# A change to a kernel

A Trainium2 kernel in raw Bass. Each change is traced through the code before it is run; then its result is given, and at the end why.

## The inputs

From the reference program:

~~~python
kernel_name = 'mk_gnn_preln_d2_gnn_r8_4a5d30'
~~~

The reference program's inputs, by name, type and shape:

~~~text
x: float32 [6250, 256]
src: int32 [106250]
dst: int32 [106250]
edge_attr_4: float32 [106250, 4]
edge_attr_8: float32 [106250, 8]
node_vec1: float32 [6250, 1]
L0_gnn_W_sc0: float32 [64, 64]
L0_gnn_W_sc1: float32 [64, 64]
L0_gnn_W_lin1_0: float32 [64, 64]
L0_gnn_W_lin1_1: float32 [64, 64]
L0_gnn_fc_w0: float32 [8, 64]
L0_gnn_fc_w1: float32 [64, 256]
L0_gnn_W_lin2_0: float32 [128, 64]
L0_gnn_W_lin2_1: float32 [128, 64]
L1_gnn_W0: float32 [256, 256]
L1_gnn_al0: float32 [4, 64]
L1_gnn_ar0: float32 [4, 64]
L1_gnn_b0: float32 [256]
L1_gnn_W1: float32 [256, 256]
L1_gnn_al1: float32 [4, 64]
L1_gnn_ar1: float32 [4, 64]
L1_gnn_b1: float32 [256]
~~~

## The kernel

This version passes the check below. Parts that the changes do not touch are left out, as marked.

~~~python
from contextlib import ExitStack
import concourse.bass as bass
from concourse import mybir
F32 = mybir.dt.float32
I32 = mybir.dt.int32
ACT = mybir.ActivationFunctionType
ALU = mybir.AluOpType
AX = mybir.AxisListType
P = 128
N = 6250
E = 106250
D = 256
MUL = 64
HEADS = 4
HF = D // HEADS
NBAS = 8
RN = 64
G = 8
# ... lines 19 to 23 left out
NB = 4
TW = NW // NB
PB = 2 * P
# ... lines 27 to 30 left out
QV = 3
VP = -(-(NG + NC // TW + 12) // QV)
VT = QV * VP
QT = VT // 4
REAL = NPB - 1
MIN_QUADS, MAX_QUADS = -(-NG // 4), -(-(NG + N // TW) // 4)
TR = G * HEADS
LANES = HEADS * (G + 1)
SCRATCH = 9476
ZW = D + 2 * HEADS
# ... lines 41 to 76 left out
    m.first = sb("first", [P, NG, NB + 1])
# ... lines 78 to 109 left out
def load_rest(eng, m, last_quad):
    first = eng.value_load(m.tab[0:1, bass.ds(last_quad + (3 * VT + 1 + QT), 1)], min_val=0, max_val=REAL - 1)
    lead = eng.value_load(m.tab[0:1, bass.ds(last_quad + (3 * VT + 1 + 2 * QT), 1)], min_val=1, max_val=MAX_QUADS)
    return first, lead
# ... lines 114 to 126 left out
def front_stage(nc, m):
    io = m.io
    V = nc.vector
    with ExitStack() as ctx:
# ... lines 131 to 144 left out
        b.rows = [part(P, PAIRS) for _ in range(ROW_SLOTS)]
# ... lines 146 to 182 left out
        ps_rows, ps_first = ps("rows"), ps("first")
# ... lines 184 to 188 left out
        (s_bn, s_mv, s_sd, s_rs, s_nm, s_rz, s_h, s_h_pool, s_pT, s_hT, s_pO, s_rows, s_skip) = [
            sem(n) for n in ("bn", "mv", "sd", "rs", "nm", "rz", "h", "h_pool", "pT", "hT", "pO", "rows", "skip")]
# ... lines 191 to 199 left out
        def _(sp):
# ... lines 201 to 207 left out
            def first_layer():
                sp.wait_ge(s_zero, 1)
                for c in range(2):
                    for half in range(2):
                        rows = slice(half * MUL, half * MUL + MUL)
                        at = half * MUL
# ... lines 214 to 272 left out
            def store(n):
                sp.wait_ge(s_rows, 2 * n + 2)
                r = n % ROW_SLOTS
                sp.dma_start(pairs_of(m.h_rows, n), b.rows[r]).then_inc(st_rows[r], 16)
# ... lines 277 to 302 left out
        def _(pool):
# ... lines 304 to 312 left out
            def lanes():
# ... lines 314 to 330 left out
                half = m.fac_mask[:, 0:2]
# ... lines 332 to 342 left out
            def heads():
                nc.gpsimd.memset(head_of, 0.0).then_inc(s_heads, 1)
                pool.wait_ge(s_heads, 1)
                for half in range(2):
                    for c in range(2):
                        at = c * HEADS + 2 * c + half
                        ins = nc.gpsimd.memset(head_of[half * MUL:half * MUL + MUL, at:at + 1], 1.0)
                    ins.then_inc(s_heads, 1)
                    pool.wait_ge(s_heads, half + 2)
            def attention():
                pool.wait_ge(s_w, 16 * WEIGHTS)
                nc.gpsimd.tensor_tensor(
# ... lines 355 to 357 left out
                    ALU.mult).then_inc(s_sel, 1)
            def zero(n):
                nc.gpsimd.memset(m.nodes[:, n * 4 * PB:(n + 1) * 4 * PB], 0.0)
            def hidden(n):
# ... lines 362 to 364 left out
                nc.gpsimd.tensor_scalar(b.nm[r], b.mv[r][:, 0:1], -1.0, None, ALU.mult).then_inc(s_nm, 1)
# ... lines 366 to 389 left out
        def _(pe):
# ... lines 391 to 399 left out
            def first_places():
                pe.wait_ge(s_dve, FIRST_DONE)
                nc.tensor.matmul(ps_first[:, 0:NB * NG], ones_lhs, first_f, start=True, stop=True).then_inc(s_first, 1)
# ... lines 403 to 417 left out
            def att_terms(l):
# ... lines 419 to 421 left out
                for o in range(2):
                    for c in range(2):
                        at = (2 * l + o) * 2 * HEADS
# ... lines 425 to 428 left out
            def transposes(n):
                h = tile(b.h[n % 2])
                for t in range(2):
                    pe.wait_ge(s_h if t == 0 else s_h_pool, n + 1)
                    for c in range(2):
                        ins = nc.tensor.transpose(pT[n % 2][:, c * PB + t * P:c * PB + (t + 1) * P],
                                                  h[:, t, c * P:(c + 1) * P], m.ident[:])
                ins.then_inc(s_pT, 1)
# ... lines 437 to 464 left out
        def _(dve):
# ... lines 466 to 481 left out
            def scales(n):
                r = n % 4
                dve.wait_ge(s_sd, n + 1)
                V.reciprocal(b.rs[r], b.sd[r]).then_inc(s_rs, 1)
                dve.wait_ge(s_rs, n + 1)
                z = m.nvec[:, NT + 4 * n:NT + 4 * n + 4].rearrange("p (k t) -> p k t", k=2)
                V.tensor_tensor(b.rz[r].rearrange("p (k t) -> p k t", k=2), z,
                                b.rs[r].rearrange("p (o t) -> p o t", o=1).broadcast_to([P, 2, 2]), ALU.mult).then_inc(s_rz, 1)
            def skip(n, t):
# ... lines 491 to 495 left out
                V.scalar_tensor_tensor(
                    sk[:, t, MUL:D].rearrange("p (v c) -> p v c", c=3),
                    pO[n % 2][t][:, D + MUL:2 * D].rearrange("p (c v) -> p v c", c=3), zc,
                    sk[:, t, MUL:D].rearrange("p (v c) -> p v c", c=3), ALU.mult, ALU.add).then_inc(s_skip, 1)
# ... lines 500 to 541 left out
            def table():
                dve.wait_ge(s_bc, 1)
                cnt, group, base, width, at, low, neg = [step[:, k * QV:(k + 1) * QV] for k in range(7)]
                both = step[:, 2 * QV:4 * QV].rearrange("v (k q) -> v k q", k=2)
                over_q = [VP, QV, NG]
                over_kq = [VP, 2, QV, NG]
                h = hit.rearrange("v (q g) -> v q g", q=QV)
                h2 = hit2.rearrange("v (k q g) -> v k q g", k=2, q=QV)
                done(V.tensor_tensor(h, ps_rows[0:VP, 0:NG].rearrange("v (o g) -> v o g", o=1).broadcast_to(over_q),
                                     vcol.rearrange("v (q o) -> v q o", o=1).broadcast_to(over_q), ALU.is_le))
                done(V.tensor_reduce(cnt, h, AX.X, ALU.add))
                done(V.tensor_scalar(group, cnt, -1.0, None, ALU.add))
                done(V.tensor_tensor(h, gcols.rearrange("v (o g) -> v o g", o=1).broadcast_to(over_q),
                                     group.rearrange("v (q o) -> v q o", o=1).broadcast_to(over_q), ALU.is_equal))
                done(V.tensor_tensor(h2, hit.rearrange("v (o q g) -> v o q g", o=1, q=QV).broadcast_to(over_kq),
                                     ps_rows[0:VP, NG:3 * NG].rearrange("v (k o g) -> v k o g", k=2, o=1).broadcast_to(over_kq),
                                     ALU.mult))
                done(V.tensor_reduce(both, h2, AX.X, ALU.add))
                done(V.tensor_tensor(at, vcol, width, ALU.mult))
                done(V.tensor_tensor(at, at, base, ALU.add))
                done(V.tensor_scalar(low, at, float(SPARE), None, ALU.min))
                V.tensor_copy(step_i[:, 0:QV], group)
                V.tensor_scalar(neg, low, -1.0, None, ALU.mult)
                V.tensor_scalar(step_i[:, 2 * QV:3 * QV], width, float(NW), float(NW), ALU.is_lt, ALU.mult)
                done(V.tensor_copy(step_i[:, QV:2 * QV], low))
                marks["table"] = count[0]
            def edge_flags():
                dve.wait_ge(s_dstrows, 32)
                dve.wait_ge(s_iota, 2)
                at = flags[:, 0:G * (P + 1)].rearrange("g (k j) -> g k j", k=G)
# ... lines 572 to 589 left out
            def block_places():
                dve.wait_ge(s_tabback, 64)
                block_of, first, lead = [m.tab[:, 3 * VT + 1 + k * QT:3 * VT + 1 + (k + 1) * QT] for k in range(3)]
# ... lines 593 to 636 left out
        def _(act):
# ... lines 638 to 650 left out
            def copy_hT(n):
                act.wait_ge(s_pT, n + 1)
                if n >= 2:
                    act.wait_ge(s_pO, 2 * (n - 1))
                nc.scalar.copy(b.hT[n % 2], pT[n % 2][:]).then_inc(s_hT, 1)
            def rows(n, t):
                r = n % ROW_SLOTS
                act.wait_ge(s_skip, 2 * n + t + 1)
                if t == 0 and n >= ROW_SLOTS:
                    act.wait_ge(st_rows[r], 16 * (n // ROW_SLOTS))
                zs = b.rz[n % 4][:, t:t + 1]
                nc.scalar.activation(tile(b.rows[r])[:, t, :], pO[n % 2][t][:, 0:D], ACT.Copy, scale=zs).then_inc(s_rows, 1)
            def edge_places():
                act.wait_ge(s_first, 1)
                nc.scalar.copy(m.first[:, :, 0:NB], ps_first[:, 0:NB * NG].rearrange("p (g j) -> p g j", j=NB))
                for j in range(NB):
                    at = slice(j * TW, (j + 1) * TW)
# ... lines 668 to 674 left out
            def att_weights(l):
                act.wait_ge(s_att, l + 1)
                at = 2 * l * 2 * HEADS
                nc.scalar.copy(m.wz[l][:, :, D:ZW],
                               ps_rows[:, at:at + 4 * HEADS].rearrange("p (c j) -> p c j", c=2)).then_inc(s_att_out, 1)
# ... lines 680 to 709 left out
def stage_places(nc, act, m, v, g, staged, columns, staged_ready):
    first = load_columns(act, m, v)
# ... lines 712 to 715 left out
    nc.scalar.copy(columns, m.pick_cols[:, bass.ds(first, NW)]).then_inc(staged_ready, 1)
# ... lines 717 to 721 left out
def one_hot(hot, k):
    at = ((k % 2) * NB + k // 2) * TW
    return hot[:, at:at + TW]
def conv_stage(nc, m):
    V = nc.vector
    UNIT = 4
    BLOCKS = 8
    with ExitStack() as ctx:
# ... lines 730 to 755 left out
        node = Mem()
        node.y = nodes_part(4 * PB, 1)[0]
        node.h = node.y[:, 0:2 * D]
        node.x = nodes_part(2 * D, 1)[0]
        node.hT = part(2 * PB, slots=1)[0]
        node.rows = part(2 * ZW, slots=1)[0]
        node.zero = part(1, slots=1)[0]
        node.stat, node.mv, node.sd, node.rs, node.nm = [part(w, slots=1)[0] for w in (12, 4, 2, 2, 2)]
# ... lines 764 to 768 left out
        second = Mem()
        second.y = msg[0][:, 0:4 * PB]
        second.h = second.y[:, 0:2 * D]
        second.x, second.hT, second.rows = xg[0][:, 0:2 * D], xg[1][:, 0:2 * PB], xg[2][:, 0:2 * ZW]
        second.stat, second.mv, second.sd, second.rs, second.nm = [
            xg[3][:, at:at + w] for at, w in ((0, 12), (12, 4), (16, 2), (18, 2), (20, 2))]
        node.ps, second.ps = ps_node, ps_hid
        node.tables, second.tables = [[bank, ps_w[q].rearrange("p k c f -> p (k c f)")[:, 0:2 * D]]
                                      for q, bank in enumerate((ps_node[:, :], ps_hid[:, :]))]
        ea8_in = sem("ea8_in")
        st_places = [sem(f"st_places{u}") for u in range(2)]
        x_in, y_in, s_pX, s_x1, s_bn, s_mv, s_sd, s_rs, s_nm, s_h, s_pT, s_hT, s_pZ, s_rows, st_x1, st_hT, st_rows, dve_go = [
            sem("node_" + n) for n in ("x_in", "y", "pX", "x1", "bn", "mv", "sd", "rs", "nm", "h", "pT", "hT", "pZ", "rows",
# ... lines 782 to 791 left out
        def _(sp):
# ... lines 793 to 803 left out
            def load_second_x(n, k):
                sp.wait_ge(y_in, k)
                sp.dma_start(tile(second.x), rows_of(m.x_skip, n)).then_inc(x_in, 16)
            def store_x1(n, k, b=node):
                sp.wait_ge(s_x1, k + 1)
                sp.dma_start(rows_of(m.x1_rows, n), tile(b.x)).then_inc(st_x1, 16)
            def store_hT(n, k, b=node):
                sp.wait_ge(s_hT, k + 1)
                sp.dma_start(m.hT[0][bass.ds(n, 1), :, :].rearrange("o p n -> (o p) n"), b.hT).then_inc(st_hT, 16)
            def store_rows(n, k, b=node):
                sp.wait_ge(s_rows, k * 2 + 4)
                sp.dma_start(rows_of(m.z_rows[0], n), tile(b.rows, ZW)).then_inc(st_rows, 16)
            slot = Mem()
            def step(quad, r, ahead):
# ... lines 818 to 822 left out
                if ahead >= 2:
                    sp.wait_ge(hid_ps, v + 2)
                    load(v + 2)
                if r == 1:
                    store_x1(slot.n, quad)
                if r == 2:
                    store_hT(slot.n, quad)
                if r == 3:
                    store_rows(slot.n, quad)
# ... lines 832 to 838 left out
            first, lead = load_rest(sp, m, last_quad)
            sp.wait_ge(ea8_in, last_quad * 64 + 64).then_inc(sp_done, 1)
            for st in st_places:
                sp.wait_ge(st, last_quad * 32 + 48).then_inc(sp_done, 1)
            with sp.Fori(first, REAL, 2) as n:
# ... lines 844 to 852 stand in the diff
        def _(act):
            last_quad = load_last_quad(act, m)
            def stage(v, r):
                g = stage_sources(nc, act, m, v, idx[r], idx_ready)
                stage_places(nc, act, m, v, g, staged[r], columns[r], staged_ready)
# ... lines 858 to 860 left out
            def silu(v, u):
                act.wait_ge(hid_ps, v + 1)
                nc.scalar.activation(hidT[u], ps_hid[:, :], ACT.Silu, scale=NBAS ** -0.5).then_inc(hid_ready, 1)
# ... lines 864 to 867 left out
            def hidden_state(k, b=node):
                act.wait_ge(s_nm, k + 1)
                for t in range(2):
                    ins = nc.scalar.activation(tile(b.h)[:, t, :], tile(b.x)[:, t, :], ACT.Relu,
                                               bias=b.nm[:, t:t + 1], scale=b.rs[:, t:t + 1])
                ins.then_inc(s_h, 1)
            def copy_hT(k, b=node):
                act.wait_ge(s_pT, k + 2)
                if b is node:
                    act.wait_ge(st_hT, k * 16 + 16)
                nc.scalar.copy(b.hT, b.ps[:, :]).then_inc(s_hT, 1)
            def rows(k, t):
                act.wait_ge(s_pZ, k * 2 + (t + 1))
                if t == 0:
                    act.wait_ge(st_rows, k * 16 + 16)
                nc.scalar.copy(node.rows[:, t * ZW:(t + 1) * ZW], ps_node[:, 0:ZW]).then_inc(s_rows, 1)
            def last_rows(k, t, b):
                act.wait_ge(s_pZ, k * 2 + (t + 1))
                if t == 0 and b is node:
                    act.wait_ge(st_rows, k * 16 + 16)
                nc.scalar.copy(b.rows[:, t * ZW:(t + 1) * ZW], b.tables[t][:, 0:ZW]).then_inc(s_rows, 1)
            def step(quad, r, ahead):
                v = quad * 4 + r
                if r == 2:
                    hidden_state(quad)
                if ahead >= 1:
                    silu(v + 1, (r + 1) % 2)
                act.wait_ge(unit_summed, v * 2 + 4)
                nc.scalar.copy(sums, ps_part[:, :]).then_inc(sums_ready, 1)
                if r == 1:
                    deviation_of(quad)
                if r == 2:
                    copy_hT(quad)
                if r == 3:
                    rows(quad, 1)
                if ahead >= 4:
                    stage(v + 4, r)
                if r == 2:
                    rows(quad, 0)
            for r in range(4):
                stage(r, r)
            silu(0, 0)
            all_steps(act, last_quad, step)
            first, lead = load_rest(act, m, last_quad)
# ... lines 912 to 924 stand in the diff
        def _(pool):
            last_quad = load_last_quad(pool, m)
            def step(quad, r, ahead):
                v = quad * 4 + r
                pool.wait_ge(idx_ready, v + 1).then_inc(pool_go, 1)
# ... lines 930 to 939 left out
        def _(pe):
# ... lines 941 to 944 left out
            def weights(v, u, q):
# ... lines 946 to 948 left out
                for a in range(2):
                    for half in range(2):
                        rows = slice(half * RN, half * RN + RN)
                        col = (2 * a + q) * P
                        ins = nc.tensor.matmul(ps_w[q][:, 2 * half + a, :, :].rearrange("p k f -> p (k f)"),
                                               hidT[u][rows, col:col + P], m.fc1[rows, :], start=True, stop=True)
                ins.then_inc(w_ready, 1)
            def tile_sums(v, u, q):
                pe.wait_ge(msg_ready, v * 2 + (q + 1 + UNIT))
                if q == 0:
                    pe.wait_ge(hots_ready, v + 1)
                    pe.wait_ge(sums_ready, v + 1)
                for c in range(4):
                    for j in range(NB):
                        blocks = msg[q][:, j * BLOCKS * MUL:(j + 1) * BLOCKS * MUL].rearrange("p (b f) -> p b f", b=BLOCKS)
                        out = ps_part[j * TW:(j + 1) * TW, :].rearrange("p (b f) -> p b f", b=BLOCKS)
                        at = ((q * NB + j) * 4 + c) * TW
                        if c == 0:
                            here, these = out[:, 1:BLOCKS:2, :], blocks[:, 0:4, :]
                        else:
                            here, these = out[:, 0:2 * c + 1:2 * c, :], blocks[:, 3 + c:8:4 - c, :]
                        ins = nc.tensor.matmul(here, hots[u][:, at:at + TW], these,
                                               start=(q == 0 and c == 0), stop=(q == 1), skip_group_check=True)
                ins.then_inc(unit_summed, 1)
            def window_sums(v, u):
                pe.wait_ge(sums_ready, v + 2)
# ... lines 975 to 991 left out
            def transposes(k, b=node):
                h = tile(b.h)
                pe.wait_ge(s_h, k + 2)
                for c in range(2):
                    for t in range(2):
                        ins = nc.tensor.transpose(b.ps[:, c * PB + t * P:c * PB + (t + 1) * P],
                                                  h[:, t, c * P:(c + 1) * P], m.ident[:])
                ins.then_inc(s_pT, 1)
            def table(k, t):
                pe.wait_ge(s_hT, k + 1)
                if t == 1:
                    pe.wait_ge(s_rows, k * 2 + 3)
                for c in range(2):
                    ins = nc.tensor.matmul(ps_node[:, 0:ZW], node.hT[:, c * PB + t * P:c * PB + (t + 1) * P],
                                           m.wz[0][:, c, :], start=(c == 0), stop=(c == 1))
                ins.then_inc(s_pZ, 1)
            def last_table(k, t, b):
                pe.wait_ge(s_hT, k + 1)
                for c in range(2):
                    ins = nc.tensor.matmul(b.tables[t][:, 0:ZW], b.hT[:, c * PB + t * P:c * PB + (t + 1) * P],
                                           m.wz[0][:, c, :], start=(c == 0), stop=(c == 1))
                ins.then_inc(s_pZ, 1)
            def step(quad, r, ahead):
                v = quad * 4 + r
                u = r % 2
                tile_sums(v, u, 0)
                if ahead >= 1:
# ... lines 1019 to 1022 left out
                if r == 3:
                    table(quad, 1)
                tile_sums(v, u, 1)
                if ahead >= 1:
# ... lines 1027 to 1030 left out
                if r == 2:
                    table(quad, 0)
            pe.sem_inc(summed, 1)
            pe.sem_inc(sums_ready, 1)
            pe.sem_inc(unit_summed, 2)
            pe.sem_inc(s_rows, 2)
            hidden(0)
            weights(0, 0, 0)
            weights(0, 0, 1)
            all_steps(pe, last_quad, step)
            first, lead = load_rest(pe, m, last_quad)
            with pe.Fori(first, REAL, 2) as n:
# ... lines 1043 to 1054 stand in the diff
            def products(v, r, q, gathered):
                u = (2 * r + q) % 4
                x = xg[u].rearrange("p (i b f) -> p i b f", i=UNIT, b=4)
                out = msg[q].rearrange("p (i b f) -> p i b f", i=UNIT, b=BLOCKS)
                w = ps_w[q]
                dve.wait_ge(unit_summed, v * 2 + (q + 1))
                dve.wait_ge(w_ready, v * 2 + (q + 1))
                dve.wait_ge(got[u], gathered)
                V.tensor_tensor(out[:, :, 0:8:7, :], w[:, :, 0:2, :], x[:, :, 0:1, :].broadcast_to([P, UNIT, 2, MUL]), ALU.mult)
                for k in range(2):
                    ins = V.tensor_tensor(out[:, :, 1 + 3 * k:4 + 3 * k, :], w[:, :, 2 + k:3 + k, :].broadcast_to([P, UNIT, 3, MUL]),
                                          x[:, :, 1:4, :], ALU.mult)
                ins.then_inc(msg_ready, 1)
            def one_hots(v, r, stored):
                u = r % 2
                dve.wait_ge(staged_ready, v + 1)
                if stored is not None:
                    dve.wait_ge(st_places[u], stored)
                tiles = staged[r][:, 0:G].rearrange("p (j t) -> p j t", j=NB)
                beyond = staged[r][:, G:G + NB].rearrange("p (j o) -> p j o", o=1)
                V.tensor_tensor(rel.rearrange("p (q j) -> p j q", j=NB), tiles, beyond.broadcast_to([P, NB, 2]), ALU.subtract
                                ).then_inc(rel_ready, 1)
                V.tensor_tensor(selT[u].rearrange("p (j n) -> p j n", j=NB),
                                m.drop[:, :].rearrange("p (o n) -> p o n", o=1).broadcast_to([P, NB, TW]),
                                beyond.broadcast_to([P, NB, TW]), ALU.is_equal)
                dve.wait_ge(rel_ready, v + 1)
                V.tensor_tensor(hot[u].rearrange("p (k n) -> p k n", k=G),
                                m.cols[:, :].rearrange("p (o n) -> p o n", o=1).broadcast_to([P, G, TW]),
                                rel.rearrange("p (k o) -> p k o", o=1).broadcast_to([P, G, TW]), ALU.is_equal
                                ).then_inc(hot_ready, 1)
            def node_picks(v, r):
                V.tensor_scalar(pick[r % 2], columns[r], staged[r][:, G + NB:STAGED], None, ALU.is_equal).then_inc(pick_ready, 1)
            def scaled_one_hots(v, r):
# ... lines 1088 to 1090 left out
                for k in range(0, G, few):
                    ins = V.tensor_tensor(
                        hots[r % 2].rearrange("p (k c n) -> p k c n", k=G, c=4)[:, k:k + few],
                        hot[r % 2].rearrange("p (k o n) -> p k o n", k=G, o=1)[:, k:k + few].broadcast_to([P, few, 4, TW]),
                        harmonics[r].rearrange("p (k c o) -> p k c o", k=G, o=1)[:, k:k + few].broadcast_to([P, few, 4, TW]),
# ... lines 1096 to 1103 left out
            def take_sums(n, k, windows, b=node):
# ... lines 1105 to 1107 left out
                at = node_cols[:, :, bass.ds(n * PB, PB)]
                V.tensor_copy(chunks(b.y, 4), at).then_inc(y_in, 1)
            def clear_sums(n, k):
                at = node_cols[:, :, bass.ds(n * PB, PB)]
# ... lines 1112 to 1134 left out
            def scales(k, b=node):
                dve.wait_ge(s_sd, k + 1)
                V.reciprocal(b.rs, b.sd).then_inc(s_rs, 1)
                dve.wait_ge(s_rs, k + 1)
                mean = b.mv.rearrange("p (t k) -> p t k", k=2)[:, :, 0]
                V.scalar_tensor_tensor(b.nm, mean, -1.0, b.rs, ALU.mult, ALU.mult).then_inc(s_nm, 1)
            slot = Mem()
            def step(quad, r, ahead):
# ... lines 1143 to 1147 left out
                if ahead >= 1:
                    one_hots(v + 1, (r + 1) % 4, quad * 32 + (r + 1) // 2 * 16 + 16)
                if r == 2:
                    scales(quad)
                add_window(v - 1)
                if ahead >= 1:
# ... lines 1154 to 1160 left out
                if ahead >= 1:
                    scaled_one_hots(v + 1, (r + 1) % 4)
            V.memset(node.zero, 0.0)
            dve.sem_inc(s_pT, 1)
            dve.sem_inc(msg_ready, UNIT)
            V.memset(ps_sum[:], 0.0).then_inc(added, 1)
            one_hots(0, 0, None)
# ... lines 1168 to 1175 stand in the diff
                take_sums(n + 1, k + 1, last_quad * 4 + 6, second)
# ... lines 1177 to 1184 stand in the diff
    with ExitStack() as ctx:
        def sem(name):
            return m.sems.enter_context(nc.semaphore(f"ge{layer}_" + name))
        def sb(name, shape, dt=F32):
            return ctx.enter_context(nc.sbuf_tensor(f"ge{layer}_" + name, shape, dt))
        def ps(name, shape):
            return ctx.enter_context(nc.psum_tensor(f"ge{layer}_" + name, shape, F32))
# ... lines 1192 to 1202 left out
        zg = [part(G * ZW) for r in range(4)]
# ... lines 1204 to 1208 left out
        er4 = scratch(NB * HEADS)
# ... lines 1210 to 1219 left out
        node = Mem()
        node.x, node.h, node.hT, node.skip = [part(2 * PB) for _ in range(4)]
        node.rows = part(2 * ZW)
        node.den = part(PB, HEADS)
        node.zero = part(1)
# ... lines 1225 to 1229 left out
        ps_node = ps("node", [P, 512])
# ... lines 1231 to 1233 left out
        second = Mem()
        second.x, second.h, second.hT, second.skip = [zg[0][:, i * 2 * PB:(i + 1) * 2 * PB] for i in range(4)]
        second.rows = zg[1][:, 0:2 * ZW]
        second.den = zg[1][0:HEADS, 2 * ZW:2 * ZW + PB]
        node.ps, second.ps = ps_node, ps_er
        node.tables, second.tables = [ps_node, ps_hotT], [ps_er, ps_runs]
# ... lines 1240 to 1247 left out
        (x_in, skip_in, s_max, s_den, s_pR, s_t, s_v, s_neg, s_ex, s_em, s_hT, s_pT, s_pZ, s_rows, st_hT, st_rows) = [
            sem("node_" + n) for n in ("x_in", "skip_in", "max", "den", "pR", "t", "v", "neg", "ex", "em", "hT", "pT", "pZ",
                                       "rows", "st_hT", "st_rows")]
        ROWS = 2 if layer == 0 else 1
        er_in = [sem(f"er_in{r}") for r in range(4)]
        rec_in = [sem(f"places_in{r}") for r in range(4)]
        seg_in = [sem(f"seg_in{u}") for u in range(2)]
# ... lines 1255 to 1265 stand in the diff
            return a.rearrange("p (h e) -> p e h", h=HEADS)[:, 0:G, :]
        def numerators(r):
            return zg[r].rearrange("p (k w) -> p k w", w=ZW)[:, :, D:D + HEADS]
        def head_rows(r, k, h):
            at = k * ZW + h * HF
            return zg[r][:, at:at + HF]
        @block.sync
        def _(sp):
            last_quad = load_last_quad(sp, m)
            def load_er(v, r):
                base = load_base(sp, m, v)
                sp.dma_start(erw[r], m.z_rows[layer][bass.ds(base, NW), D + HEADS:ZW]).then_inc(er_in[r], 16)
# ... lines 1278 to 1283 left out
            def load_x(n, k):
                sp.wait_ge(s_hT, k + 1)
                sp.dma_start(node.x, m.hT[layer][bass.ds(n, 1), :, :].rearrange("o p n -> (o p) n")).then_inc(x_in, 16)
# ... lines 1287 to 1289 left out
            def load_second(n, k):
                sp.wait_ge(s_den, k)
                sp.dma_start(second.x, m.hT[layer][bass.ds(n, 1), :, :].rearrange("o p n -> (o p) n")).then_inc(x_in, 16)
                if layer == 1:
                    sp.dma_start(tile(second.skip), rows_of(m.x1_rows, n)).then_inc(skip_in, 16)
            def store_hT(n, k, b=node):
                sp.wait_ge(s_hT, k + 2)
                sp.dma_start(m.hT[1][bass.ds(n, 1), :, :].rearrange("o p n -> (o p) n"), b.hT).then_inc(st_hT, 16)
            def store_rows(n, k, b=node):
                sp.wait_ge(s_rows, k * ROWS + 2 * ROWS)
                if layer == 0:
                    sp.dma_start(rows_of(m.z_rows[1], n), tile(b.rows, ZW)).then_inc(st_rows, 16)
                else:
                    sp.dma_start(rows_of(m.io["out"], n), tile(b.rows)).then_inc(st_rows, 16)
# ... lines 1304 to 1310 left out
            def step(quad, r, ahead):
# ... lines 1312 to 1323 left out
                if ahead >= 2:
                    sp.wait_ge(diff_ready, v + 1)
# ... lines 1326 to 1335 left out
            first, lead = load_rest(sp, m, last_quad)
# ... lines 1337 to 1341 left out
            with sp.Fori(first, REAL, 2) as n:
# ... lines 1343 to 1350 left out
                for st in (st_hT, st_rows) if layer == 0 else (st_rows,):
                    sp.wait_ge(st, k * 16 + 48).then_inc(sp_done, 1)
        @block.scalar
        def _(act):
# ... lines 1355 to 1358 left out
            def exponential(k, b=node):
                act.wait_ge(s_v, k + 1)
                nc.scalar.activation(b.h, b.x, ACT.Relu, scale=-1.0).then_inc(s_neg, 1)
                act.wait_ge(s_neg, k + 1)
                nc.scalar.activation(b.h, b.h, ACT.Exp, scale=-1.0).then_inc(s_ex, 1)
                act.wait_ge(s_ex, k + 1)
                nc.scalar.activation(b.ps[:, :], b.h, ACT.Copy, bias=-1.0).then_inc(s_em, 1)
            def rows(k, t):
                act.wait_ge(s_pZ, k * 2 + (t + 1))
                if t == 0:
                    act.wait_ge(st_rows, k * 16 + 16)
                nc.scalar.copy(node.rows[:, t * ZW:(t + 1) * ZW], ps_node[:, 0:ZW]).then_inc(s_rows, 1)
            def last_rows(k, t, b):
                act.wait_ge(s_pZ, k * 2 + (t + 1))
                if t == 0 and b is node:
                    act.wait_ge(st_rows, k * 16 + 16)
                nc.scalar.copy(b.rows[:, t * ZW:(t + 1) * ZW], b.tables[t][:, 0:ZW]).then_inc(s_rows, 1)
# ... lines 1376 to 1379 left out
            def exponentials(v, r, u):
                act.wait_ge(diff_ready, v + 1)
                nc.scalar.activation(ps_ex.rearrange("p (k h) -> p k h", k=G), lanes(diff[u]), ACT.Exp)
                nc.scalar.activation(numerators(r), lanes(diff[u]), ACT.Exp).then_inc(ex_ready, 1)
                nc.scalar.activation(fac[u][:, :], m.fac_mask[:, :], ACT.Exp, bias=fd[u][:, 0:1]).then_inc(ex_ready, 1)
            exponentials(0, 0, 0)
            def step(quad, r, ahead):
                v = quad * 4 + r
                u = r % 2
                if ahead >= 2:
                    copy_hotT(v + 2)
# ... lines 1391 to 1410 stand in the diff
            with act.Fori(first, REAL, 2) as n:
                k = n + lead
                exponential(k)
                exponential(k + 1, second)
                if layer == 0:
                    for t in range(2):
                        last_rows(k, t, node)
                    for t in range(2):
                        last_rows(k + 1, t, second)
        @block.gpsimd
        def _(pool):
            last_quad = load_last_quad(pool, m)
            def step(quad, r, ahead):
                v = quad * 4 + r
                pool.wait_ge(idx_ready, v + 1).then_inc(pool_go, 1)
                for q, released in ((0, half_summed), (1, part_summed)):
                    pool.wait_ge(released, v + 1).then_inc(pool_go, 1)
                    for k in range(q, G, 2):
                        nc.gpsimd.indirect_dma_start(
                            zg[r][:, k * ZW:(k + 1) * ZW], None, m.z_rows[layer],
                            bass.IndirectOffsetOnAxis(ap=idx[r][:, k:k + 1], axis=0)).then_inc(got[r], 16)
            pool.sem_inc(half_summed, 4)
            all_steps(pool, last_quad, step)
        @block.tensor
        def _(pe):
# ... lines 1436 to 1446 left out
            def spread_er(v):
                pe.wait_ge(hotT_ready, v + 2)
                W = NB * HEADS
# ... lines 1450 to 1456 left out
            def line_up(v):
                pe.wait_ge(ends_ready, v + 1).then_inc(pe_go, 1)
                for k in range(2):
                    at = slice(k * LANES, (k + 1) * LANES)
                    ins = nc.tensor.matmul(lv[:, at], ends[:, P - 1 + k:P + k], m.perm[:, at],
# ... lines 1462 to 1469 left out
            def transpose_max(v):
                pe.wait_ge(max_ready, v + 1).then_inc(pe_go, 1)
                nc.tensor.transpose(ps_max, top, m.ident[0:LANES, 0:LANES]).then_inc(maxT_ready, 1)
            def factors(v, u):
                pe.wait_ge(ex_ready, v * 2 + 2)
                pe.wait_ge(added, v + 1)
                nc.tensor.matmul(ps_sum[u][:, FAC:FAC + 2], m.lane_sel[:, 0:P], fac[u][:, 0:2],
# ... lines 1477 to 1486 stand in the diff
                    k = 2 * j + q
                    ins = nc.tensor.matmul(ps_part[j * TW:(j + 1) * TW, 0:D + HEADS], one_hot(hot[r], k),
                                           zg[r][:, k * ZW:k * ZW + D + HEADS], start=(q == 0), stop=(q == 1),
                                           skip_group_check=True)
                return ins
            def window_sums(v, r):
                u = r % 2
                pe.wait_ge(sums_ready, v + 2)
# ... lines 1495 to 1499 left out
            def spread(k, b=node):
                pe.wait_ge(s_den, k + 1)
                if b is node:
# ... lines 1503 to 1507 left out
            def table(k, t):
                pe.wait_ge(s_hT, k + 2)
                if t == 1:
                    pe.wait_ge(s_rows, k * 2 + 3)
                for c in range(2):
                    ins = nc.tensor.matmul(ps_node[:, 0:ZW], node.hT[:, c * PB + t * P:c * PB + (t + 1) * P],
                                           m.wz[1][:, c, :], start=(c == 0), stop=(c == 1))
                ins.then_inc(s_pZ, 1)
            def last_table(k, t, b):
                pe.wait_ge(s_hT, k + 2)
                for c in range(2):
                    ins = nc.tensor.matmul(b.tables[t][:, 0:ZW], b.hT[:, c * PB + t * P:c * PB + (t + 1) * P],
                                           m.wz[1][:, c, :], start=(c == 0), stop=(c == 1))
                ins.then_inc(s_pZ, 1)
# ... lines 1522 to 1528 left out
            pe.sem_inc(sums_ready, 1)
            pe.sem_inc(part_summed, 4)
# ... lines 1531 to 1538 left out
            hand_back(0)
            transpose_max(0)
            spread_er(1)
            block_er(2, 2, 16)
            transpose_hot(2, 2)
            transpose_scores(1, 1)
# ... lines 1545 to 1567 stand in the diff
                if ahead >= 2:
# ... lines 1569 to 1574 stand in the diff
                k = n + lead
                spread(k)
                spread(k + 1, second)
                if layer == 0:
                    for t in range(2):
                        last_table(k, t, node)
                    for t in range(2):
                        last_table(k + 1, t, second)
                else:
                    to_rows(k)
                    to_rows(k + 1, second)
        @block.vector
        def _(dve):
# ... lines 1588 to 1590 left out
            def place_er(v):
                dve.wait_ge(er4_ps, v + 1)
                V.tensor_tensor(er4.rearrange("p (j h) -> p j h", j=NB),
                                m.quarters[:, :].rearrange("p (j o) -> p j o", o=1).broadcast_to([P, NB, HEADS]),
                                ps_er4.rearrange("p (o h) -> p o h", o=1).broadcast_to([P, NB, HEADS]),
                                ALU.mult).then_inc(er4_ready, 1)
            def scores(v, r, gathered):
                dve.wait_ge(er_ready, v + 1)
                dve.wait_ge(got[r], gathered)
                el = zg[r].rearrange("p (a q w) -> p q a w", q=2, w=ZW)[:, :, :, D:D + HEADS]
# ... lines 1601 to 1605 left out
                V.scalar_tensor_tensor(lanes(score[r % 2]), by_tile, NEG_SLOPE, by_tile, ALU.mult, ALU.max
# ... lines 1607 to 1624 left out
            def finish_tiles(v, u):
                dve.wait_ge(fwd_ready, v + 1)
                V.tensor_tensor_scan(top[:, ::-1], seg[u][:, P:0:-1], ahead_max[:, ::-1], ends[:, P:P + 1], ALU.add, ALU.max
                                     ).then_inc(max_ready, 1)
                dve.wait_ge(max_ready, v + 1)
                V.scalar_tensor_tensor(fd[u][:, :], ends[:, P - 1:P], seg[u][:, 0:1], top[:, 0:1],
                                       ALU.add, ALU.subtract)
            def differences(v, u):
                dve.wait_ge(maxT_ready, v + 1)
                V.tensor_tensor(lanes(diff[u]), lanes(score[u]), lanes(ps_max), ALU.subtract).then_inc(diff_ready, 1)
            def scale_rows(r, first, last):
                rows = zg[r].rearrange("p (k w) -> p k w", w=ZW)[:, first:last:2, 0:D].rearrange("p k (h f) -> p k h f", h=HEADS)
                by = ps_ex.rearrange("p (k h o) -> p k h o", k=G, o=1)[:, first:last:2]
                return V.tensor_tensor(rows, rows, by.broadcast_to([P, len(range(first, last, 2)), HEADS, HF]), ALU.mult)
            def scale_even_rows(v, r):
# ... lines 1640 to 1645 stand in the diff
                first = cols[:, :, bass.ds(base, 1)]
                V.tensor_tensor(first, first, ps_sum[u][:, FAC:FAC + 2].rearrange("p (c o) -> p c o", o=1), ALU.mult)
                V.tensor_tensor(den[:, bass.ds(base, 1)], den[:, bass.ds(base, 1)], ps_sum[u][0:HEADS, FAC + 2:FAC + 3],
                                ALU.mult).then_inc(scaled, 1)
            def add_window(v, u, base):
                dve.wait_ge(scaled, v + 2)
# ... lines 1652 to 1655 left out
            def denominators(n, k, windows, b=node):
                if b is node:
# ... lines 1658 to 1662 left out
            def node_state(n, k, loaded, b=node):
# ... lines 1664 to 1666 left out
                V.tensor_tensor(t, cols[:, :, bass.ds(n * PB, PB)], t, ALU.mult).then_inc(s_t, 1)
                dve.wait_ge(s_t, k + 1)
                for c in range(2):
                    ins = V.scalar_tensor_tensor(x[:, c, :], x[:, c, :], m.bias[layer][:, c:c + 1], t[:, c, :],
                                                 ALU.add, ALU.add)
                ins.then_inc(s_v, 1)
            def clear_sums(n):
                every = chunks(m.nodes[:, 0:3 * NC], 3)
                V.tensor_copy(every[:, :, bass.ds(n * PB, PB)],
                              node.zero.rearrange("p (c o) -> p c o", c=1).broadcast_to([P, 3, PB]))
            def elu(k, b=node):
                dve.wait_ge(s_em, k + 1)
                if layer == 0 and b is node:
                    dve.wait_ge(st_hT, k * 16 + 16)
                V.scalar_tensor_tensor(b.hT, b.x, 0.0, b.ps[:, :], ALU.max, ALU.add).then_inc(s_hT, 1)
            def output(k, loaded, b=node):
                dve.wait_ge(s_pT, k + 1)
                dve.wait_ge(skip_in, loaded)
                if b is node:
                    dve.wait_ge(st_rows, k * 16 + 16)
                V.tensor_tensor(b.rows[:, 0:2 * D], b.ps[:, :], b.skip, ALU.add).then_inc(s_rows, 1)
# ... lines 1688 to 1708 left out
            def step(quad, r, ahead):
# ... lines 1710 to 1713 left out
                if r == 0:
                    slot.base = load_base(dve, m, v - 1)
                base = slot.base
                if ahead >= 1:
                    over_tiles(v + 1, 1 - u)
                scale_first(v - 1, 1 - u, base)
# ... lines 1720 to 1726 stand in the diff
                if ahead >= 1:
                    into_tiles(v + 1, 1 - u)
                if ahead >= 3:
# ... lines 1730 to 1735 stand in the diff
                    slot.base = load_base(dve, m, v)
# ... lines 1737 to 1742 stand in the diff
                    node_state(slot.n, quad, quad * 16 + 16)
                    if layer == 0:
                        clear_sums(slot.n)
# ... lines 1746 to 1754 stand in the diff
                denominators(n + 1, k + 1, last_quad * 4 + 6, second)
                node_state(n, k, k * 16 + 32)
                node_state(n + 1, k + 1, k * 16 + 32, second)
                if layer == 0:
                    clear_sums(n)
                    clear_sums(n + 1)
                elu(k)
                elu(k + 1, second)
                if layer == 1:
                    output(k, k * 16 + 32)
                    output(k + 1, k * 16 + 32, second)
def build(nc, io):
    with ExitStack() as ctx:
# ... lines 1768 to 1772 left out
        for layer in range(2):
            with nc.cleanup_on_exit():
                m.sems = ExitStack()
                gat_stage(nc, m, layer)
def kernel(**inputs):
# ... lines 1778 to 1781 left out
    def padded(rows, n, fill=0):
        out = np.full((n,) + rows.shape[1:], fill, rows.dtype)
        out[:rows.shape[0]] = rows
# ... lines 1785 to 1812 left out
~~~

## The check

Each version is built for the chip and then run in the instruction-level simulator with its race detector on. The run must end, and the outputs must be finite and agree with the reference within bounds. A version can fail by a data race, a semaphore race, a deadlock, NaN or inf, wrong values, a read of memory that it has not written, or a refusal by the build. The simulator fills memory that was never written with NaN and refuses most reads of bytes that still belong to an earlier tile. The race detector takes semaphore waits and drains, with what follows from them, as order. Queue order serves between TensorE's matmuls and transposes, except in the row-tile case below; on another engine it does not order a compute instruction's write after an earlier compute instruction's read, whatever the distance. It also counts as data races, when nothing orders them, two engines on one PSUM bank and 32-partition quadrant, reads included; two matmuls from different row tiles of one tiling mode into one bank and quadrant; and two Pool instructions in which different Q7 cores both read or both write the same 16 partitions, the cores being counted from each operand's start partition. A wait on an engine's compute instruction covers its earlier compute instructions. Most reads of SBUF or PSUM bytes last written under another tensor's name are refused, padding included.

## Change 1, to the kernel above

~~~diff
--- before.py
+++ after.py
@@ -844,9 +844,12 @@
                 k = n + lead
                 load_x(n, k)
                 load_second_x(n + 1, k + 1)
-                for part_of in (store_x1, store_hT, store_rows):
-                    part_of(n, k)
-                    part_of(n + 1, k + 1, second)
+                store_x1(n, k)
+                store_x1(n + 1, k + 1, second)
+                for b in (node, second):
+                    own = 0 if b is node else 1
+                    store_hT(n + own, k + own, b)
+                    store_rows(n + own, k + own, b)
                 for st in (st_x1, st_hT, st_rows):
                     sp.wait_ge(st, k * 16 + 48).then_inc(sp_done, 1)
         @block.scalar
@@ -912,13 +915,13 @@
             with act.Fori(first, REAL, 2) as n:
                 k = n + lead
                 deviation_of(k)
+                hidden_state(k)
+                copy_hT(k)
                 deviation_of(k + 1, second)
-                hidden_state(k)
                 hidden_state(k + 1, second)
-                copy_hT(k)
-                copy_hT(k + 1, second)
                 for t in range(2):
                     last_rows(k, t, node)
+                copy_hT(k + 1, second)
                 for t in range(2):
                     last_rows(k + 1, t, second)
         @block.gpsimd
@@ -1043,12 +1046,11 @@
                 k = n + lead
                 outputs(k)
                 outputs(k + 1, second)
-                transposes(k)
-                transposes(k + 1, second)
-                for t in range(2):
-                    last_table(k, t, node)
-                for t in range(2):
-                    last_table(k + 1, t, second)
+                for b in (node, second):
+                    own = k if b is node else k + 1
+                    transposes(own, b)
+                    for t in range(2):
+                        last_table(own, t, b)
         @block.vector
         def _(dve):
             last_quad = load_last_quad(dve, m)
@@ -1168,8 +1170,8 @@
             node_picks(0, 0)
             scaled_one_hots(0, 0)
             all_steps(dve, last_quad, step)
+            first, lead = load_rest(dve, m, last_quad)
             add_window(last_quad * 4 + 3)
-            first, lead = load_rest(dve, m, last_quad)
             with dve.Fori(first, REAL, 2) as n:
                 k = n + lead
                 take_sums(n, k, last_quad * 4 + 6)
@@ -1177,8 +1179,8 @@
                 clear_sums(n, k)
                 clear_sums(n + 1, k + 1)
                 state(n, k, k * 16 + 32)
+                scales(k)
                 state(n + 1, k + 1, k * 16 + 32, second)
-                scales(k)
                 scales(k + 1, second)
 def gat_stage(nc, m, layer):
     V = nc.vector
@@ -1255,11 +1257,11 @@
         got = [sem(f"gathered{r}") for r in range(4)]
         (sp_done, pe_go, idx_ready, pool_go, hotT_ps, hotT_ready, er4_ps, er4_ready,
          er_ready, raw_ready, score_ready, eT_ready, ends_ready, lv_ready, state_ready, ini_ready, init_ready, fwd_ready,
-         max_ready, maxT_ready, diff_ready, ex_ready, rows_scaled, rows_act_ready, half_summed, part_summed, sums_ready, scaled,
+         max_ready, maxT_ready, diff_ready, ex_ready, rows_scaled, rows_act_ready, last_odd_rows, half_summed, part_summed, sums_ready, scaled,
          summed, added) = [
             sem(n) for n in ("sp_done", "pe_go", "idx_ready", "pool_go", "hotT_ps", "hotT_ready", "er4_ps", "er4_ready", "er_ready", "raw_ready", "score_ready",
                              "eT_ready", "ends_ready", "lv_ready", "state_ready", "ini_ready", "init_ready", "fwd_ready",
-                             "max_ready", "maxT_ready", "diff_ready", "ex_ready", "rows_scaled", "rows_act_ready",
+                             "max_ready", "maxT_ready", "diff_ready", "ex_ready", "rows_scaled", "rows_act_ready", "last_odd_rows",
                              "half_summed", "part_summed", "sums_ready", "scaled", "summed", "added")]
         block = ctx.enter_context(nc.Block())
         def lanes(a):
@@ -1391,20 +1393,26 @@
                 if ahead >= 4:
                     stage_sources(nc, act, m, v + 4, idx[r], idx_ready)
                 act.wait_ge(ex_ready, v * 2 + 2)
-                for k in range(1, G, 2):
-                    for h in range(HEADS):
-                        at = k * ZW + D + h
-                        ins = nc.scalar.activation(head_rows(r, k, h), head_rows(r, k, h), ACT.Copy,
-                                                   scale=zg[r][:, at:at + 1])
-                ins.then_inc(rows_act_ready, 1)
+                if ahead >= 1:
+                    for k in range(1, G, 2):
+                        for h in range(HEADS):
+                            at = k * ZW + D + h
+                            ins = nc.scalar.activation(head_rows(r, k, h), head_rows(r, k, h), ACT.Copy,
+                                                       scale=zg[r][:, at:at + 1])
+                    ins.then_inc(rows_act_ready, 1)
+                last = ahead < 4
+                if r == 1 and last:
+                    exponential(quad)
+                if r == 2 and last and layer == 0:
+                    rows(quad, 0)
                 act.wait_ge(part_summed, v + 5)
                 act.wait_ge(summed, v + 1)
                 nc.scalar.copy(sums, ps_part[:, 0:D + HEADS]).then_inc(sums_ready, 1)
                 if ahead >= 1:
                     exponentials(v + 1, (r + 1) % 4, 1 - u)
-                if r == 1:
+                if r == 1 and not last:
                     exponential(quad)
-                if r >= 2 and layer == 0:
+                if layer == 0 and (r == 3 or r == 2 and not last):
                     rows(quad, r - 2)
             all_steps(act, last_quad, step)
             first, lead = load_rest(act, m, last_quad)
@@ -1477,10 +1485,12 @@
                                  start=True, stop=True, skip_group_check=True)
                 nc.tensor.matmul(ps_sum[u][0:HEADS, FAC + 2:FAC + 3], m.lane_sel[:, P:], fac[u][:, 2:3],
                                  start=False, stop=True, skip_group_check=True)
-            def tile_sums(v, r, q):
+            def tile_sums(v, r, q, ahead):
                 if q == 0:
                     pe.wait_ge(rows_scaled, v + 1)
                     pe.wait_ge(sums_ready, v + 1)
+                elif ahead == 0:
+                    pe.wait_ge(last_odd_rows, 1)
                 else:
                     pe.wait_ge(rows_act_ready, v + 1)
                 for j in range(NB):
@@ -1545,23 +1555,26 @@
             def step(quad, r, ahead):
                 v = quad * 4 + r
                 u = r % 2
+                last = ahead < 4
                 if ahead >= 1:
                     line_up(v + 1)
-                tile_sums(v, r, 0).then_inc(half_summed, 1)
+                tile_sums(v, r, 0, ahead).then_inc(half_summed, 1)
                 if ahead >= 1:
                     hand_back(v + 1)
                 if ahead >= 2:
                     spread_er(v + 2)
                 if ahead >= 3:
                     block_er(v + 3, (r + 3) % 4, quad * 16 + (16 if r == 0 else 32))
-                tile_sums(v, r, 1).then_inc(part_summed, 1)
+                tile_sums(v, r, 1, ahead).then_inc(part_summed, 1)
                 if ahead >= 1:
                     transpose_max(v + 1)
                 if r == 0:
                     spread(quad)
-                if r >= 2 and layer == 0:
+                if layer == 0 and not last and r >= 2:
                     table(quad, r - 2)
-                if r == 2 and layer == 1:
+                if layer == 0 and last and r == 1:
+                    table(quad, 0)
+                if layer == 1 and r == (1 if last else 2):
                     to_rows(quad)
                 if ahead >= 3:
                     transpose_hot(v + 3, (r + 3) % 4)
@@ -1569,6 +1582,8 @@
                     transpose_scores(v + 2, u)
                 factors(v, u)
                 window_sums(v, r)
+                if layer == 0 and last and r == 3:
+                    table(quad, 1)
             all_steps(pe, last_quad, step)
             first, lead = load_rest(pe, m, last_quad)
             with pe.Fori(first, REAL, 2) as n:
@@ -1640,6 +1655,13 @@
                 dve.wait_ge(ex_ready, v * 2 + 1)
                 scale_rows(r, 0, NB)
                 scale_rows(r, NB, G).then_inc(rows_scaled, 1)
+            def scale_last_odd_rows(r):
+                rows = zg[r].rearrange("p (k w) -> p k w", w=ZW)[:, 1:G:2, 0:D].rearrange("p k (h f) -> p k h f", h=HEADS)
+                by = numerators(r).rearrange("p k (h o) -> p k h o", o=1)[:, 1:G:2]
+                for half in (slice(0, NB // 2), slice(NB // 2, NB)):
+                    ins = V.tensor_tensor(rows[:, half], rows[:, half],
+                                          by[:, half].broadcast_to([P, NB // 2, HEADS, HF]), ALU.mult)
+                ins.then_inc(last_odd_rows, 1)
             def scale_first(v, u, base):
                 dve.wait_ge(summed, v + 2)
                 dve.wait_ge(added, v + 2)
@@ -1720,7 +1742,7 @@
                 add_window(v - 1, 1 - u, base)
                 if r == 0:
                     denominators(slot.n, quad, quad * 4 + 2)
-                if r == 2:
+                if r == 2 and ahead >= 4:
                     elu(quad)
                 if r == 3 and layer == 1:
                     output(quad, quad * 16 + 16)
@@ -1730,6 +1752,8 @@
                     place_er(v + 3)
                 if ahead >= 1:
                     finish_tiles(v + 1, 1 - u)
+                if r == 1 and ahead < 4:
+                    elu(quad)
                 if ahead >= 2:
                     scores(v + 2, (r + 2) % 4, quad * 128 + (128 if r < 2 else 256))
                 if r < 3:
@@ -1737,6 +1761,8 @@
                 if ahead >= 1:
                     differences(v + 1, 1 - u)
                     scale_even_rows(v + 1, (r + 1) % 4)
+                if ahead == 1:
+                    scale_last_odd_rows((r + 1) % 4)
                 if ahead >= 2:
                     within_tiles(v + 2, u, quad * 64 + ((r + 2) // 2 + 1) * 32)
                 if r == 0:
@@ -1746,9 +1772,9 @@
             all_steps(dve, last_quad, step)
             last = last_quad * 4 + 3
             base = load_base(dve, m, last)
+            first, lead = load_rest(dve, m, last_quad)
             scale_first(last, 1, base)
             add_window(last, 1, base)
-            first, lead = load_rest(dve, m, last_quad)
             with dve.Fori(first, REAL, 2) as n:
                 k = n + lead
                 denominators(n, k, last_quad * 4 + 6)
~~~

### Trace

1. Hunks in order.
 - conv SP tail: store_x1 for both blocks, then hT and rows per block (s_x1, s_hT, s_rows, st_*).
 - conv ACT tail: hidden_state(k) and copy_hT(k) run before deviation_of(k+1), and last_rows(k) before copy_hT(k+1).
 - conv PE tail: transposes and last_table run per block (ps_node, ps_w[0], then ps_hid, ps_w[1]).
 - conv DVE: load_rest comes earlier, and scales(k) precedes state(n+1).
 - gat: new semaphore last_odd_rows.
 - gat ACT: odd-row scaling only if `ahead >= 1`; in the last quad exponential and rows(quad, 0) come before the sums copy.
 - gat PE: tile_sums takes `ahead`; table and to_rows move in the last quad.
 - gat DVE: scale_last_odd_rows, elu at r == 1 of the last quad, load_rest earlier.

2. Meaning of `ahead`. all_steps is left out. The guards (`ahead >= 4` for v+4, `ahead >= 1` for v+1) fit 4 in looping quads and 3 - r in the last quad: 3, 2, 1, 0. So `ahead < 4` marks the last quad, `ahead == 1` is r = 2 and `ahead == 0` is r = 3. scale_last_odd_rows((2+1)%4) takes zg[3] and runs once per layer.

3. conv tail waits. Take K = last_quad+1 as the first k. ACT hidden_state(K) waits s_nm K+1. DVE gives that from scales(K), which waits s_sd K+1 from ACT deviation_of(K), the first ACT item. PE transposes(K) waits s_h K+2, the printed offset for one block further. ACT copy_hT(K) waits s_pT K+2; the seed `dve.sem_inc(s_pT, 1)` plus K+1 transposes makes K+2. PE last_table(K) waits s_hT K+1. ACT then runs deviation_of(K+1), for which DVE state(n+1) follows scales(K). PE transposes(K+1) needs s_h K+3 from hidden_state(K+1). last_rows(K) needs s_pZ 2K+1 and 2K+2, both issued on PE before transposes(K+1). Could ACT's last_rows(K) before copy_hT(K+1) close a cycle? PE needs nothing from copy_hT(K+1) until last_table(K+1). No cycle.

4. conv tail memory. last_table(K, 0) overwrites ps_node, which copy_hT(K) read; the s_hT wait orders it. last_table(K, 1) writes ps_w[0], now ahead of transposes(K+1). Its last DVE readers are products, which precede DVE's scales(K), and s_nm, s_h and s_hT carry that order. In the second trip ps_w[0] is rewritten after s_hT for K+2, whose copy on ACT follows last_rows(K). Since ACT and PE are different engines, is queue order on ACT enough for that read? A wait on an engine's compute instruction covers its earlier compute instructions, so it is. transposes(K+1) writes ps_hid after state for `second`, through s_h.

5. conv reuse of hT and rows. SP waits store_rows at s_rows 2K+4: the seed of 2 and 2K+2 copies. store_hT for second waits s_hT K+2. In the next trip copy_hT(K+2) waits st_hT 16K+48, which requires both stores of the first trip; copy_hT(K+3), later on ACT, is covered too. last_rows(K+2) waits st_rows 16K+48 likewise. Two in-flight stores share st_hT, and the Trainium skill's DMA page warns that a partial count can be filled by a later DMA; these waits take the full total, so the mixing does no harm. The waits of SP's stores never block ACT inside the same trip: SP issues the trip's loads before them, and ACT's waits on `st_hT` and `st_rows` ask only for stores of earlier trips or quads.

6. conv DVE scalars. scales(K) reads node.sd and node.mv and writes node.rs and node.nm. state(n+1) uses second's own pieces in xg[3], at 0 to 21. The next trip's state(n+2) overwrites node.mv; outputs(K+2) on PE comes after transposes(K), which follows s_nm. The body of state is left out, but its buffer argument is b.

7. load_rest moved earlier. It only reads m.tab into registers, and add_window's base stays held in both orders. Closed.

8. last_odd_rows writers and readers. exponentials(3) writes numerators(3) with ex_ready 2v+1. DVE scale_even_rows(v+1) waits `ex_ready, v * 2 + 1` for that v, then scale_last_odd_rows follows on the same queue, so the numerators have landed. zg[3]'s gathers were awaited through `got` in scores. Operands: rows[:, half] is [128, 2, 4, 64] and by is [128, 2, 4, 1] broadcast; both are SBUF starting at partition 0, so the two-input quadrant hazard in the Trainium skill's VectorE page does not arise. The writes touch columns 0:D of tiles 1, 3, 5, 7 and the scalars lie at D to D+3, so nothing overlaps. The second half increments, and the wait on it covers the first. PE waits `last_odd_rows, 1` before q = 1 of r = 3. ACT skips that step's scaling, so the rows are scaled exactly once; values agree, since ACT used the same numerators.

9. Last-quad exponential and elu. DVE r = 0 runs node_state, which gives s_v quad+1. ACT r = 1 does copy_hotT(v+2) (PE's transpose_hot was issued in step r = 0), its odd scaling (needs ex_ready, ready from step 0), then exponential into ps_node. DVE r = 1 reaches elu after finish_tiles(v+1), which needs PE's line_up and hand_back, both issued before PE's new table. PE tile_sums(v, 1) needs rows_act_ready, given before exponential. transpose_max(v+1) needs max_ready, given before elu. Then table(quad, 0) waits s_hT quad+2, i.e. elu. DVE differences(v+1) needs maxT_ready, issued on PE before table. No circle among the three.

10. Reuse around elu. hT was read by table(quad-1, 1): that gives s_pZ, ACT rows(quad-1, 1), then exponential, s_em and elu. The store of hT is covered by `st_hT, k * 16 + 16`. In layer 1, to_rows(quad-1) gave s_pT, awaited by DVE output(quad-1). On ACT, the rewrite of node.h after its earlier read passes through s_em, DVE, then s_v. ps_node is written by exponential after node_state's read (s_v) and by table after elu's read (s_hT).

11. rows and table in the last quad. ACT r = 2 rows(quad, 0) waits s_pZ 2q+1, issued by PE in r = 1. PE r = 3 ends with table(quad, 1), waiting s_rows 2q+3 (seed 2, as the `ROWS` offsets and waits imply). ACT r = 3 copies sums, which window_sums awaits, and only then rows(quad, 1) waits s_pZ 2q+2. PE passes window_sums before table, so it completes. DVE's scale_first(last) needs summed, given before table. In layer 1 to_rows at r = 1 precedes output at r = 3.

12. Tail after the last quad. load_x(n, K) waits s_hT K+1, which elu(last_quad) satisfies after reading node.x. spread(K) on ps_node keeps its left-out wait; the count of s_rows at the quad's end, 2q+4, is as before.

13. The riskiest new access is DVE's scaling of zg[3]'s odd rows, closed by ex_ready before and last_odd_rows after. The moved tail reads are closed by s_hT and s_pT. No fault remains on the printed lines; the residual doubt is in the hidden bodies. The forecast is a pass.

Verdict before the run: it passes the check (chance of passing: 83 in 100).

### Result

The version passed the check. It also gave the right result on a Trainium2 chip.

## Why change 1 passed

A near version failed with a data race:

~~~text
PsumBankConflict: PSUM bank conflict (core 0): PE WRITE(ge0_part) and the earlier DVE READ(ge0_part) both use PSUM bank 5, partitions 0-31, and nothing orders them: the earlier instruction is DVE instruction #4391 and engine PE is only synchronized with DVE instructions through #4389.
Prior Instruction I-7441 : DVE TensorTensor out=[dt.float32@nodes_set+27624:[[33280, 128], [528, 2], [1, 256]]] in=[dt.float32@nodes_set+27624:[[33280, 128], [528, 2], [1, 256]], dt.float32@ge0_part_set+500:[[512, 128], [8, 2], [1, 4], [0, 64]]] op=AluOpType.mult  update:S[ge0_last_odd_rows]++1
[cut]
~~~

From that version to this one:

~~~diff
--- before.py
+++ after.py
@@ -1657,6 +1657,10 @@
                 scale_rows(r, NB, G).then_inc(rows_scaled, 1)
             def scale_last_odd_rows(r):
-                scale_rows(r, 1, NB)
-                scale_rows(r, NB + 1, G).then_inc(last_odd_rows, 1)
+                rows = zg[r].rearrange("p (k w) -> p k w", w=ZW)[:, 1:G:2, 0:D].rearrange("p k (h f) -> p k h f", h=HEADS)
+                by = numerators(r).rearrange("p k (h o) -> p k h o", o=1)[:, 1:G:2]
+                for half in (slice(0, NB // 2), slice(NB // 2, NB)):
+                    ins = V.tensor_tensor(rows[:, half], rows[:, half],
+                                          by[:, half].broadcast_to([P, NB // 2, HEADS, HF]), ALU.mult)
+                ins.then_inc(last_odd_rows, 1)
             def scale_first(v, u, base):
                 dve.wait_ge(summed, v + 2)
~~~

The weakest place is `scale_last_odd_rows`, which adds DVE work after the increment that releases PE. DVE `scale_even_rows` ends with `rows_scaled`. PE's `tile_sums(v, r, 0, ahead)` waits only for `rows_scaled` and `sums_ready`, then writes `ps_part`. The wait on `last_odd_rows` comes later, before q = 1. So between `rows_scaled` and `last_odd_rows`, DVE must stay out of that PSUM bank. It does, because `by = numerators(r)...` reads the scalars from `zg[r]`, and the rows lie there too. Every operand is in SBUF, and PE's q = 0 reads only the even tiles.

The near version called `scale_rows`, whose `by` is `ps_ex`. Its message shows that operand inside `ge0_part_set` at +500, in bank 5, with the update `ge0_last_odd_rows`. PE was ordered only through DVE #4389, while the read was #4391. #4389 is likely the even-row instruction that increments `rows_scaled`. The same `ps_ex` read is safe in `scale_even_rows`, because PE waits `rows_scaled` first.

The rule is in the message and in the Trainium skill's PSUM page: two engines may not use one bank and quadrant at once, even at disjoint columns. The moved last-quad calls are ordered by `s_v`, `s_em`, `s_hT`, `s_pZ` and `s_rows`.

The trace in hindsight. The pass was forecast mainly through step 8, which found both new operands in SBUF, the scalars landed through `ex_ready`, and q = 1 held by `last_odd_rows`. It used the SBUF placement only against the quadrant hazard. It never asked whether q = 0, released by `rows_scaled`, could run beside the new DVE reads, nor noted that `ps_ex` shares a bank with `ps_part`. Step 2 rested on the left-out `all_steps`, steps 3 and 9 on unseen seeds of `s_h` and `s_hT` (their waits at k + 2 count one more than the printed increments give), step 6 on the body of `state`, step 11 on an unseen `s_rows` seed, and step 12 on the hidden wait in `spread`. The pass settles these doubts for the simulator, and the separate chip run gave the right result.

To carry over. When work is added to an engine after the increment that lets TensorE write a PSUM bank, check whether any new operand lies in that bank, at whatever columns, and which wait covers it.
